# A change to a kernel

A Trainium2 kernel in raw Bass. Each change is traced through the code before it is run; then its result is given, and at the end why.

## The inputs

From the reference program:

~~~python
kernel_name = 'mk_vit_tower_d2_tok_img768_r4_fd49d6'
~~~

The reference program's inputs, by name, type and shape:

~~~text
x: float32 [8, 3, 64, 64]
L0_tok_W0: float32 [64, 48]
L0_tok_b0: float32 [64]
L0_tok_W1: float32 [64, 192]
L0_tok_b1: float32 [64]
L0_tok_W2: float32 [64, 768]
L0_tok_b2: float32 [64]
L0_tok_Wf: float32 [192, 192]
L0_tok_bf: float32 [192]
L0_tok_idx0: int32 [4096]
L0_tok_idx1: int32 [1024]
L0_tok_idx2: int32 [256]
L0_attn_w_in: float32 [576, 192]
L0_attn_w_out: float32 [192, 192]
L0_ffn_router_w: float32 [8, 192]
L0_ffn_w1: float32 [8, 192, 768]
L0_ffn_w2: float32 [8, 768, 192]
L1_attn_W_attn: float32 [192, 576]
L1_attn_b_attn: float32 [576]
L1_attn_P_q: float32 [192, 96]
L1_attn_P_k: float32 [192, 96]
L1_attn_P_v: float32 [192, 96]
L1_attn_W_back: float32 [96, 192]
L1_attn_W_proj: float32 [192, 192]
L1_attn_b_proj: float32 [192]
L1_ffn_Wr: float32 [8, 192]
L1_ffn_W1: float32 [8, 768, 192]
L1_ffn_b1: float32 [8, 768]
L1_ffn_W2: float32 [8, 192, 768]
L1_ffn_b2: float32 [8, 192]
L1_ffn_sW1: float32 [768, 192]
L1_ffn_sb1: float32 [768]
L1_ffn_sW2: float32 [192, 768]
L1_ffn_sb2: float32 [192]
~~~

## The kernel

This version passes the check below. Parts that the changes do not touch are left out, as marked.

~~~python
import concourse.bass as bass
import numpy as np
from concourse import mybir
from contextlib import ExitStack
F32 = mybir.dt.float32
BF16 = mybir.dt.bfloat16
F16 = mybir.dt.float16
I32 = mybir.dt.int32
U32 = mybir.dt.uint32
U8 = mybir.dt.uint8
ALU = mybir.AluOpType
ACT = mybir.ActivationFunctionType
AX = mybir.AxisListType
B, CH, IMG = 8, 3, 64
S, D = 256, 192
T = B * S
P = 128
NT = T // P
DC = D // 2
GP = 16
EMB = 64
H = 12
# ... lines 23 to 25 left out
E, FF = 8, 768
FC = FF // P
# ... lines 28 to 34 left out
    def __init__(self, eng, sem, turn=None, each=0):
        self.eng, self.sem, self.n, self.turn, self.each = eng, sem, 0, turn, each
    def link(self, ins):
        self.n += 1
        ins.then_inc(self.sem, 1)
        self.eng.wait_ge(self.sem, self.n if self.turn is None else self.turn * self.each + self.n)
    def end(self):
        assert self.n == self.each
class Core:
    def __init__(self, nc, ctx):
        self.nc, self.ctx, self.sems, self.kept, self.done = nc, ctx, [], [], []
        self.h = self.sb("h", [P, NT, D], F32)
        self.ident = self.sb("ident", [P, P], F32)
        self.ident16 = self.sb("ident16", [P, P], F16)
        self.identb = self.sb("identb", [P, P], BF16)
# ... lines 50 to 54 left out
    def sb(self, name, shape, dt=F32, ctx=None, side="left"):
        return (ctx or self.ctx).enter_context(self.nc.sbuf_tensor(name, shape, dt, side=side))
    def ps(self, name, shape, dt=F32, ctx=None):
        return (ctx or self.ctx).enter_context(self.nc.psum_tensor(name, shape, dt))
    def sem(self, name):
        self.sems.append(self.nc.alloc_semaphore(name))
        return self.sems[-1]
    def lasting(self, name):
        self.kept.append(self.nc.alloc_semaphore(name))
# ... lines 64 to 71 left out
    def reuse_semaphores(self, last=False):
# ... lines 73 to 77 left out
MATRICES = ("m0_w1", "m0_w2", "m1_w1", "m1_w2", "sh_w1", "sh_w2")
class Weigher:
    def __init__(self, c, a, tag, first, last, ctx, buffers=3, stage=None, places=None, pieces=None, early=0, shared=0):
        self.c, self.a, self.first, self.last = c, a, first, last
# ... lines 82 to 92 left out
        rows, width = src.shape
        return self.places[self.place[n]][0:rows, 0:width], src, self.c.peaks[0:rows, m, e:e + 1]
    def load(self, sp, first=0, last=None):
        for n in range(first, len(self.pieces) if last is None else last):
# ... lines 97 to 99 left out
            dst, src, _ = self.piece(n)
# ... lines 101 to 103 left out
    def total(self, act, n):
        src, _, out = self.piece(n)
        self.wait_staged(act, n)
        act.activation(src, src, ACT.Abs, accum_out=out).then_inc(self.weighed, 1)
# ... lines 108 to 110 left out
        self.c.nc.vector.tensor_reduce(out, src, AX.X, ALU.max, apply_absolute_value=True)\
            .then_inc(self.weighed, 1)
    def in_turn(self, i, q):
        m, e = self.pieces[0][0], bass.ds(i * 2 + q, 1)
        rows, width = self.a[MATRICES[m]].shape[1:]
        return (self.stage[0:rows, q, 0:width], self.a[MATRICES[m]][e].rearrange("e r w -> (e r) w"),
                self.c.peaks[0:rows, m, e])
    def load_turn(self, sp, i):
        for q in range(2):
            if not isinstance(i, int) or i > 0:
                sp.wait_ge(self.weighed, i * 2 + q - 1)
            dst, src, _ = self.in_turn(i, q)
# ... lines 123 to 126 left out
        self.c.nc.vector.tensor_reduce(out, src, AX.X, ALU.max, apply_absolute_value=True)\
# ... lines 128 to 146 left out
class Pieces:
    WIDTH = (2 * FF, FC * D)
# ... lines 149 to 152 left out
    def __init__(self, c, a, ctx):
        self.c, self.a = c, a
        up, down = (2 * E * w for w in self.WIDTH)
        self.room = c.sb("m0_pieces", [P, up + down + 8 * FF], F16, ctx, side="right")
        self.w1 = self.room[:, 0:up].rearrange("p (r w) -> p r w", r=2)
        self.w2 = self.room[:, up:up + down].rearrange("p (r w) -> p r w", r=2)
# ... lines 159 to 167 left out
    def piece(self, n):
        e, down = n // 2, n % 2
        w = self.WIDTH[down]
        dst = (self.w1, self.w2)[down]
# ... lines 172 to 177 left out
        before = [m for m in range(n) if self.PLACE[m] == self.PLACE[n]]
# ... lines 179 to 182 left out
    def frame(self, act):
        ident = self.c.ident
# ... lines 185 to 187 left out
        act.activation(self.minus[:], self.c.ident16[:], ACT.Copy, scale=-1.0).then_inc(self.framed, 1)
# ... lines 189 to 204 left out
    def keep_low(self, act, n, banks):
        src, hi, lo, scale = self.piece(n)
        for i, at, w in self.thirds(n):
            act.wait_ge(self.differed, i + 1)
            act.activation(lo[:, at], banks[i % len(banks)][:, 0:w], ACT.Copy).then_inc(self.lowered, 1)
# ... lines 210 to 213 left out
class Projection:
# ... lines 215 to 221 left out
        self.top = c.sb("a0_top", [P, 8], F32, ctx)
# ... lines 223 to 238 left out
    def whole(self, dve, link, maxima):
        v, col = self.c.nc.vector, self.col
        link(v.tensor_scalar(self.sc[:, 0:2], maxima, 1e-8, 1.0 / QMAX, ALU.max, ALU.mult))
        link(v.reciprocal(self.sc[:, 2:4], self.sc[:, 0:2]))
        v.tensor_scalar(self.win, self.win, col["i_w"][0:DC], MAGIC, ALU.mult, ALU.add)
        link(v.tensor_scalar(self.wof, self.wof, col["i_wo"][0:DC], MAGIC, ALU.mult, ALU.add))
        v.tensor_scalar(self.wi, self.win, MAGIC, None, ALU.subtract)
# ... lines 246 to 252 stand in the diff
    st, sc, top, peak, col, wi = c.stats, proj.sc, proj.top, proj.peak, proj.col, proj.wi
    with ExitStack() as s:
# ... lines 255 to 281 stand in the diff
        sd = c.sb("ln0_sd", [P, 2, B], F32, s)
# ... lines 283 to 285 left out
        pt = c.ps("pt", [P, 4, 512], F32, s)
        po = c.ps("po", [P, 4, 512], F32, s)
        loaded, indexed, gathered1, gathered2 = (
# ... lines 289 to 312 stand in the diff
            return g if g < 4 else BANK[g - 4]
# ... lines 314 to 318 left out
        with nc.Block(no_gpsimd_drain=True) as block:
            @block.sync
            def _(sp):
                sp.dma_start(idx1[:], a["idx1"]).then_inc(indexed, 16)
                sp.dma_start(idx2[:], a["idx2"]).then_inc(indexed, 16)
# ... lines 324 to 329 stand in the diff
                                          (out, zero[:], D)):
                    sp.dma_start(dst[T:T + 2 * P].rearrange("(c p) d -> p c d", p=P),
                                 zeros.unsqueeze(1).to_broadcast([P, 2, width])).then_inc(cleared, 16)
                weigher.load(sp, 0, 6)
# ... lines 334 to 339 stand in the diff
                        sp.dma_start(scratch["qk0"].rearrange("(m p) (b a t) -> m a p b t", p=DC, a=2, t=P)[m, half],
# ... lines 341 to 352 left out
            def _(pool):
                pool.memset(zero[:], 0.0).then_inc(zeroed, 1)
                pool.wait_ge(indexed, 48)
                for j in range(8):
                    pool.indirect_dma_start(g1[:, j, :], None, a["p1"], bass.IndirectOffsetOnAxis(
                        ap=idx1[:, j:j + 1], axis=0)).then_inc(gathered1, 16)
# ... lines 359 to 365 stand in the diff
                            pool.wait_ge(*HOLDS[half * GP + j])
# ... lines 367 to 372 left out
            def _(pe):
# ... lines 374 to 381 stand in the diff
                                                       xn[:, half, b + j, k * DC:(k + 1) * DC], c.ident[:])
                    last.then_inc(xturned, 1)
                def project(i):
                    pe.wait_ge(xlow, 2 * i + 2)
                    for m in range(EACH):
                        n = i * EACH + m
# ... lines 388 to 394 stand in the diff
                                    last = nc.tensor.matmul(po[0:DC, n % 4, :], wi[:, k, m * DC:(m + 1) * DC],
                                                            xs[:, part, k, i * 512:(i + 1) * 512],
                                                            start=(k + part == 0), stop=(k + part == 2))
                        else:
                            for j in range(2):
                                t = 4 * i + 2 * (m - 4) + j
                                for k in range(2):
                                    for part in range(2):
                                        last = nc.tensor.matmul(po[:, n % 4, j * D:(j + 1) * D],
                                                                xs[:, part, k, t * P:(t + 1) * P],
# ... lines 405 to 498 stand in the diff
            @block.scalar
            def _(act):
# ... lines 501 to 509 left out
                def x_copy(g):
# ... lines 511 to 516 left out
                    last.then_inc(copied, 1)
                def take(i, m0, m1):
                    for m in range(m0, m1):
                        n = i * EACH + m
                        act.wait_ge(multiplied, n + 1)
                        if m < 4:
                            act.activation(qk_of(i, m), po[0:DC, n % 4, :].rearrange("p (b t) -> p b t", b=4), ACT.Copy,
                                           scale=1.0 / XS).then_inc(taken, 1)
# ... lines 525 to 561 stand in the diff
                    x_high(g + 1)
# ... lines 563 to 569 stand in the diff
                root(1)
# ... lines 571 to 585 left out
                act.activation(pad[:, 3:6, 0:S], raw[:, 3:6, 0:S], ACT.Identity, bias=magic[:, 1:2]).then_inc(lifted, 1)
                act.wait_ge(lifted, 2)
            @block.vector
            def _(dve):
                v = nc.vector
# ... lines 591 to 610 stand in the diff
                    v.tensor_scalar(rs[:, half], mv[:, half, :, 1], EPS, None, ALU.add).then_inc(spread, 1)
                    dve.wait_ge(rooted, half + 1)
                    link(v.reciprocal(rs[:, half], sd[:, half]))
                    for b in range(B):
                        v.tensor_scalar(xn[:, half, b, :], tiles[:, half, b, :], mv[:, half, b, 0:1],
                                        rs[:, half, b:b + 1], ALU.subtract, ALU.mult).then_inc(normed, 1)
                def x_low(g):
                    dve.wait_ge(xhigh, g + 1)
                    v.scalar_tensor_tensor(xs[:, 1, :, g * S:(g + 1) * S],
                                           pt[0:DC, bank_of(g), :].rearrange("p (k t) -> p k t", k=2), XS,
# ... lines 621 to 625 left out
                def peaks_of(i, m0, m1):
                    for m in range(m0, m1):
                        dve.wait_ge(taken, i * EACH + m + 1)
                        if m < 4:
                            last = v.tensor_reduce(mx[0:DC, m // 2, 2 * i + m % 2:2 * i + m % 2 + 1], qk_of(i, m),
                                                   AX.XY, ALU.max, apply_absolute_value=True)
                        else:
# ... lines 633 to 650 stand in the diff
                dve.wait_ge(gathered2, 16 * 2)
# ... lines 652 to 677 stand in the diff
# ... lines 678 to 685 left out
                v.tensor_reduce(top[:, 2:5], mx[:], AX.X, ALU.max).then_inc(peaked, 1)
# ... lines 687 to 699 left out
def attention0(c, a, scratch, out, proj, pieces, held):
    nc = c.nc
    RMAX, RABS = bass.bass_isa.ReduceOp.max, bass.bass_isa.ReduceOp.absmax
    sc, top, peak, room, wout, col = proj.sc, proj.top, proj.peak, proj.room, proj.wout, proj.col
    with ExitStack() as s:
# ... lines 705 to 707 left out
        vf = ctx0
# ... lines 709 to 718 left out
        with ExitStack() as s1:
# ... lines 720 to 739 left out
            weigher = Weigher(c, a, "a0n", 0, 4, lent, places=[early_w[:, n, :] for n in range(2)] +
# ... lines 741 to 747 left out
            NR, COUNT, LAST = 6, B * H * 2, 8
# ... lines 749 to 752 left out
            lg, rc, parts, rows, sel = (once[:, places[n]:places[n + 1]] for n in range(5))
            lg = lg.rearrange("p (b h t) -> p b h t", b=B, h=H)
            parts = parts.bitcast(BF16).rearrange("p (b t r h) -> p b t r h", b=B, t=2, r=NR)
            rows = rows[0:NR * H].bitcast(BF16).rearrange("r (b q) -> r b q", b=B)
            sel = sel[0:NR * H].bitcast(BF16).rearrange("r (h q) -> r h q", h=H)
            with ExitStack() as s2:
# ... lines 759 to 763 left out
                def score(pe, n, k, padded=None):
                    g, img = n % 3, k % B
                    if img < PADDED:
                        if img and padded:
                            pe.wait_ge(padded, 2 * img)
                        for qt in range(2):
                            for j in range(4):
                                r0, t0 = 32 * j, img * S
# ... lines 772 to 789 left out
                with nc.Block(no_gpsimd_drain=True) as block:
# ... lines 791 to 819 left out
                    def _(act):
                        def pad_image(img):
                            t0 = img * S
                            for r, name in enumerate(("f_q", "f_k")):
# ... lines 824 to 827 left out
                                act.activation(pad[:, 3 * r:3 * r + 3, t0:t0 + S], part, ACT.Identity,
                                               bias=magic[:, 1:2]).then_inc(padded, 1)
# ... lines 830 to 1001 left out
                measured, peaked, reduced = (c.sem(f"a0c_{n}") for n in ("measured", "peaked", "reduced"))
# ... lines 1003 to 1204 left out
                        def keep(b):
                            act.wait_ge(multiplied, b + 1)
                            act.activation(y[:, b % 2, (b // 2) * 512:(b // 2 + 1) * 512], py[:, b % 4, :],
                                           ACT.Copy).then_inc(ykept, 1)
# ... lines 1209 to 1335 left out
def experts(c, a, scratch, layer, total_d, prepared=None, following=None, back=None, pieces=None):
# ... lines 1337 to 1345 left out
    NV, PARTS = 4, 3
    xn_d = scratch["xn"]
    W = 2 * FF
    with ExitStack() as s:
        xT = c.sb(f"{L}_xT", [P, 3, T], F16, s)
        w1 = c.sb(f"{L}_w1", [P, 2, E * W], F16, s)[:] if layer else pieces.w1
        w2 = c.sb(f"{L}_w2", [P, 2, E * FC * D], F16, s)[:] if layer else pieces.w2
# ... lines 1353 to 1361 left out
        ones = c.sb(f"{L}_ones", [P, P], BF16, s) if layer else None
        xg = c.sb(f"{L}_xg", [P, 2, 2, ROW], F16, s)
        got = (c.sem(f"{L}f_got0"), c.sem(f"{L}f_got1"))
        based = c.sem(f"{L}_based")
# ... lines 1366 to 1579 left out
                    def keep(g):
                        act.wait_ge(turned, g + 1)
                        act.activation(xT[:, :, g * S:(g + 1) * S],
                                       ptx[:, g % 4, 0:3 * S].rearrange("p (k t) -> p k t", k=3), ACT.Copy)\
                           .then_inc(kept_a, 1)
# ... lines 1585 to 1656 left out
                    def keep(g):
                        dve.wait_ge(turned, g + 1)
                        v.tensor_copy(xT[:, :, g * S:(g + 1) * S],
                                      ptx[:, g % 4, 0:3 * S].rearrange("p (k t) -> p k t", k=3)).then_inc(kept_v, 1)
# ... lines 1661 to 1872 left out
                    def add(m):
                        pool.wait_ge(out, m + 1)
                        if m >= 1:
                            pool.wait_ge(stored[(m - 1) % 2], moved((m - 1) // 2, (m - 1) % 2))
                        for j, n in enumerate(columns(m)):
                            pool.indirect_dma_start(
                                total_d, bass.IndirectOffsetOnAxis(ap=token[:, n:n + 1], axis=0),
                                yo[:, m % 2, j, :], None, compute_op=ALU.add).then_inc(stored[m % 2], 16)
# ... lines 1881 to 2082 left out
        self.c, self.a, self.nc, self.pu, self.xT, self.b2, self.ones = c, a, c.nc, pu, xT, b2, ones
        self.stage = c.sb("sh_stage", [P, 2, 2 * FF], F32, ctx)
        self.w1 = c.sb("sh_w1", [P, 2, 2 * FF], F16, ctx)
        self.w2 = c.sb("sh_w2", [P, 2, FC * D], F16, ctx)
# ... lines 2087 to 2094 left out
        self.py = c.ps("sh_py", [P, 2, 512], F32, ctx)
# ... lines 2096 to 2128 left out
        parts = Chain(pool, self.split).link
        bias, mine, own, scale = self.bb[:, 0:D], self.bb[:, D:D + 1], self.bb[:, D + 1:D + 2], self.bb[:, D + 2:]
# ... lines 2131 to 2138 left out
        src, dst, scale = self.matrices[i]
# ... lines 2140 to 2142 left out
        src, dst, scale = self.matrices[i]
# ... lines 2144 to 2199 left out
    def add(self, dve, t):
        h = self.c.h
        dve.wait_ge(self.downed, t + 1)
        self.nc.vector.scalar_tensor_tensor(h[:, t, :], self.py[:, t % 2, 0:D], self.result_unit, h[:, t, :],
                                            ALU.mult, ALU.add).then_inc(self.added, 1)
class Halves:
    WIDTH = (2 * FF, FC * D)
    COUNT, FRONT, RAW, PARTS = 2 * E, 7, 4, 3
# ... lines 2208 to 2210 left out
        self.parts = c.sb("hv_parts", [P, self.PARTS, 2, 2 * FF], F16, ctx)
# ... lines 2212 to 2226 left out
        raw, parts, scale = self.tiles(n)
# ... lines 2228 to 2232 left out
        raw, parts, scale = self.tiles(n)
# ... lines 2234 to 2236 left out
        raw, parts, scale = self.tiles(n)
# ... lines 2238 to 2245 left out
class Folded:
    PARTS = 3
# ... lines 2248 to 2260 left out
        self.top = c.sb("a1_top", [P, 3], F32, ctx)
# ... lines 2262 to 2271 left out
        for dst, name in ((self.wa, "wa"), (self.pm, "pm"), (self.wb, "wb"), (self.wp, "wp"), (self.rowc, "rowc"),
                          (self.mask, "mask")):
# ... lines 2274 to 2276 left out
        rows = DC + m
# ... lines 2278 to 2316 left out
        link = Chain(dve, self.chain).link
# ... lines 2318 to 2343 left out
def attention1(c, a, scratch, weights, back):
    nc = c.nc
    PARTS = 3
    KS = PARTS * HD1
    VW = PARTS * HD1 + 1
    XS, DOWN, ROW = 4096.0, 2.0 ** -22, float(2 ** 15)
    PRODUCTS = ((0, 0), (0, 1), (1, 0))
    GROUPS = H // 4
    wo, rowc, mask, wch, wc1 = weights.wo, weights.rowc, weights.mask, weights.wch, weights.wc1
    vscale, sscale = weights.vscale, weights.sscale
    with ExitStack() as s:
# ... lines 2355 to 2358 left out
        with ExitStack() as s1:
# ... lines 2360 to 2543 left out
            with ExitStack() as s2:
# ... lines 2545 to 2700 left out
                raised, taken, high = ((c.sem(f"a1c_{n}0"), c.sem(f"a1c_{n}1")) for n in ("raised", "taken", "high"))
                mixed, lowered = ([c.sem(f"a1c_{n}{b}") for b in range(4)] for n in ("mixed", "lowered"))
                turns = B // 2
                with nc.Block(no_gpsimd_drain=True) as block:
# ... lines 2705 to 2777 left out
                    def _(dve):
# ... lines 2779 to 2805 left out
                        def turn(i):
                            for img in range(2):
                                v.tensor_copy(vnow[:, img], vp[:, bass.ds(i * 4 + 2 * img, 2), :, :])\
                                 .then_inc(copied, 1)
# ... lines 2810 to 2821 left out
        with ExitStack() as s1:
            cT = c.sb("a1_cT", [DK + 1, T], F32, s1)
            pt = c.ps("a1_ptt", [P, 4, 512], F32, s1)
            py = c.ps("a1_py", [P, 4, 512], F32, s1)
            turned, kept, multiplied, added, oneset, measured = (
                c.sem(f"a1o_{n}") for n in ("turned", "kept", "multiplied", "added", "oneset", "measured"))
            c.retire()
            with nc.Block(no_gpsimd_drain=True) as block:
                @block.tensor
                def _(pe):
                    for g in range(4):
# ... lines 2833 to 2836 left out
                        last.then_inc(turned, 1)
                    pe.wait_ge(oneset, 1)
                    for t in range(NT):
                        pe.wait_ge(kept, t // 4 + 1)
                        if t >= 4:
                            pe.wait_ge(added, t - 3)
# ... lines 2843 to 2845 left out
                def _(act):
                    for g in range(4):
                        act.wait_ge(turned, g + 1)
                        act.activation(cT[0:DK, g * 512:(g + 1) * 512], pt[0:DK, g, :], ACT.Copy).then_inc(kept, 1)
                @block.vector
                def _(dve):
                    nc.vector.memset(cT[DK:DK + 1, :], 1.0).then_inc(oneset, 1)
                    for t in range(NT):
                        dve.wait_ge(multiplied, t + 1)
                        nc.vector.tensor_tensor(c.h[:, t, :], py[:, t % 4, 0:D], c.h[:, t, :], ALU.add)\
                          .then_inc(added, 1)
                        if t >= 1:
                            dve.wait_ge(added, t)
                            nc.vector.bn_stats(c.stats[:, t - 1, :], c.h[:, t - 1, :])
                    dve.wait_ge(added, NT)
                    nc.vector.bn_stats(c.stats[:, NT - 1, :], c.h[:, NT - 1, :]).then_inc(measured, 1)
                    dve.wait_ge(measured, 1)
    return halves
def program(nc, a, out, scratch):
    with ExitStack() as ctx:
# ... lines 2866 to 2868 left out
        with ExitStack() as held:
            proj = Projection(c, a, held)
# ... lines 2871 to 2880 left out
        c.reuse_semaphores(last=True)
def interpolation(n_in, n_out):
    pos = np.clip((np.arange(n_out, dtype=np.float32) + np.float32(0.5)) * np.float32(n_in / n_out)
                  - np.float32(0.5), 0, n_in - 1).astype(np.float32)
    low = np.floor(pos).astype(np.int32)
    high = np.minimum(low + 1, n_in - 1)
    w = pos - low
    m = np.zeros((n_in, n_out), np.float32)
    np.add.at(m, (low, np.arange(n_out)), 1.0 - w)
    np.add.at(m, (high, np.arange(n_out)), w)
    return m
def layout(i):
# ... lines 2893 to 2895 left out
    f["p0"] = x.transpose(2, 3, 0, 1).reshape(4096, B * 3)
    f["p1"] = x.reshape(B, 3, 32, 2, 32, 2).transpose(2, 4, 0, 3, 5, 1).reshape(1024, B * 12)
    f["p2"] = x.reshape(B, 3, 16, 4, 16, 4).transpose(2, 4, 0, 3, 5, 1).reshape(256, B * 48)
# ... lines 2899 to 2912 stand in the diff
    f["w_in"] = i["L0_attn_w_in"].T.reshape(2, DC, 3 * D).transpose(1, 0, 2)
    f["w_out"] = i["L0_attn_w_out"].T.reshape(2, DC, D).transpose(1, 0, 2)
    f["sel6"] = np.broadcast_to(np.tile(np.eye(H), (6, 1))[:, :, None], (6 * H, H, P)).astype(bfloat16)
# ... lines 2916 to 2952 left out
    row = np.arange(P) % 32
# ... lines 2954 to 2974 left out
~~~

## The check

Each version is built for the chip and then run in the instruction-level simulator with its race detector on. The run must end, and the outputs must be finite and agree with the reference within bounds. A version can fail by a data race, a semaphore race, a deadlock, NaN or inf, wrong values, a read of memory that it has not written, or a refusal by the build. The simulator fills memory that was never written with NaN and refuses most reads of bytes that still belong to an earlier tile.

## Change 1, to the kernel above

~~~diff
--- before.py
+++ after.py
@@ -246,7 +246,6 @@
         v.tensor_scalar(self.wout[:], self.wof, MAGIC, None, ALU.subtract).then_inc(self.weighed, 1)
 def embed(c, a, scratch, out, proj, xnT, vf, views, scale_of, weigher):
     nc = c.nc
-    Z = 97
     XS = 4096.0
     EACH = 6
     xn, xs, qk, raw, pad, magic, early, rest = views
@@ -255,27 +254,29 @@
         idx0 = c.sb("idx0", [P, 2, GP], I32, s)
         idx1 = c.sb("idx1", [P, 8], I32, s)
         idx2 = c.sb("idx2", [P, 2], I32, s)
-        f0 = rest[0:48, 0:T].rearrange("p (a b t) -> p a b t", a=2, b=B)
+        lt = rest[:, 0:T].rearrange("p (a b t) -> p a b t", a=2, b=B)
         pixels = 2 * B * GP * CH
         g0 = rest[:, T:T + pixels].rearrange("p (a j f) -> p a j f", a=2, j=GP)
-        r0 = rest[:, T + pixels:T + 2 * pixels].rearrange("p (a b f) -> p a b f", a=2, b=B)
+        r0 = rest[:, T + pixels:T + pixels + 2 * B * EMB].rearrange("p (a b f) -> p a b f", a=2, b=B)
         views_of, at = [], 0
-        for parts, outer, inner in ((P, 8, B * 12), (P, 2, B * 48), (P, B, 8 * 12), (P, B, 2 * 48), (DC, B, P),
-                                    (DC, B, P), (Z, B, D)):
+        for parts, outer, inner in ((P, 8, B * 12), (P, 2, B * 48), (P, B, 8 * 12), (P, B, 2 * 48), (DC, 2, B * 64),
+                                    (DC, B, P)):
             views_of.append(early[0:parts, at:at + outer * inner].rearrange("p (n w) -> p n w", n=outer))
             at += outer * inner
-        g1, g2, r1, r2, f1, f2, z = views_of
-        w0 = c.sb("w0", [EMB, 48], F32, s)
-        w1 = c.sb("w1", [DC, 2, EMB], F32, s)
+        g1, g2, r1, r2, f1, f2 = views_of
+        w0 = c.sb("w0", [EMB, EMB], F32, s)
+        w1 = c.sb("w1", [EMB, 2, DC], F32, s)
         w2 = c.sb("w2", [DC, 8, EMB], F32, s)
-        wf = c.sb("wf", [EMB, 3, D], F32, s)
-        wz = c.sb("wz", [48, D], F32, s)
+        wfe = c.sb("wfe", [P, D], F32, s)
+        wfm = c.sb("wfm", [EMB + 1, D], F32, s)
+        w1f = c.sb("w1f", [DC, 2, D], F32, s)
         zero = c.sb("zero", [P, D], F32, s)
-        bl = c.sb("bl", [EMB, 3], F32, s)
-        bias = c.sb("bias", [Z, D], F32, s)
-        up = c.sb("up", [Z, S], F32, s)
-        o1 = c.sb("o1", [EMB, B * 64], F32, s)
-        o2 = c.sb("o2", [EMB, B * 16], F32, s)
+        bl = c.sb("bl", [P, 2], F32, s)
+        blw = c.sb("blw", [P, 2, P], F32, s)
+        zb = c.sb("zb", [P, D], F32, s)
+        up2 = c.sb("up2", [P, 2, 16], F32, s)
+        seg = c.sb("seg", [P, B, EMB], F32, s)
+        zz = vf[:].rearrange("p (b a) d -> p a b d", a=2)[:, 1]
         most = c.sb("tok_most", [2, 1], F32, s)
         wide = c.sb("tok_wide", [2, P], F32, s)
         mv = c.sb("ln0_mv", [P, 2, B, 2], F32, s)
@@ -289,24 +290,24 @@
             c.sem(n) for n in ("tok_loaded", "tok_indexed", "tok_gathered1", "tok_gathered2"))
         gathered0 = (c.sem("tok_gathered0a"), c.sem("tok_gathered0b"))
         ordered, zeroed, cleared = c.sem("tok_ordered"), c.sem("tok_zeroed"), c.sem("tok_cleared")
-        turned, kept, summed, biased, mixed, zkept, based, hkept, fused, added = (
-            c.sem(n) for n in ("tok_turned", "tok_kept", "tok_summed", "tok_biased", "tok_mixed", "tok_zkept",
-                               "tok_based", "tok_hkept", "tok_fused", "tok_added"))
-        folded, wkept, brow, zset, crossed, widened = (
-            c.sem(f"tok_{n}") for n in ("folded", "wkept", "brow", "zset", "crossed", "widened"))
+        turned, kept, summed, shifted, planted, mixed, zkept, hkept, fused, measured = (
+            c.sem(n) for n in ("tok_turned", "tok_kept", "tok_summed", "tok_shifted", "tok_planted", "tok_mixed",
+                               "tok_zkept", "tok_hkept", "tok_fused", "tok_measured"))
+        folded, wkept, sown, bkept, zset, crossed, widened, raised = (
+            c.sem(f"tok_{n}") for n in ("folded", "wkept", "sown", "bkept", "zset", "crossed", "widened", "raised"))
         chain = c.sem("tok_chain")
         (spread, rooted, normed, xturned, copied, xhigh, xlow, multiplied, taken, peaked, reduced, fixed,
          lifted) = (
             c.sem(f"a0p_{n}") for n in ("spread", "rooted", "normed", "xturned", "copied", "xhigh", "xlow",
                                         "multiplied", "taken", "peaked", "reduced", "fixed", "lifted"))
         put, spaced, warmed = c.sem("a0p_put"), c.sem("a0p_spaced"), c.sem("a0p_warmed")
-        consts = ((c.ident[:], "ident"), (w1[:], "W1"), (w2[:], "W2"), (wf[:], "Wf"), (bl[:], "bl"), (w0[:], "W0"),
-                  (up[:], "up"), (bias[Z - 1:Z, :], "bf"), (c.identb[:], "identb"), (c.ident16[:], "ident16"))
+        consts = ((w1[:], "W1"), (wfm[:], "Wfm"), (c.ident[:], "ident"), (bl[:], "bl"), (wfe[:], "Wfe"), (w0[:], "W0"),
+                  (w2[:], "W2"), (up2[:], "up2"), (c.identb[:], "identb"), (c.ident16[:], "ident16"))
         LOADS = 16 * len(consts)
         tiles = c.h[:].rearrange("p (b a) d -> p a b d", a=2)
         xnT_h = xnT[:].rearrange("p k (b a t) -> p k a b t", a=2, t=P)
         vf_h = vf[:].rearrange("p (b a) d -> p a b d", a=2)
-        BANK = (2, 3, 0, 1)
+        BANK = (1, 2, 3, 0)
         def pair(bank):
             return bank[:, 0:2 * D].rearrange("p (j d) -> p j d", j=2)
         def bank_of(g):
@@ -324,6 +325,10 @@
                 sp.dma_start(idx0[:], a["idx0"]).then_inc(indexed, 16)
                 for dst, name in consts:
                     sp.dma_start(dst, a[name]).then_inc(loaded, 16)
+                for half in range(2):
+                    for rows, first in ((slice(EMB, P), 0), (slice(0, EMB), 1)):
+                        sp.dma_start(lt[rows, half, first:B:2, :], a["up1"][:, half:half + 1, :]
+                                     .to_broadcast([EMB, B // 2, P])).then_inc(raised, 16)
                 proj.load(sp)
                 sp.wait_ge(zeroed, 1)
                 for dst, zeros, width in ((scratch["xn"], zero[:].bitcast(F16), 2 * D), (scratch["h"], zero[:], D),
@@ -334,6 +339,7 @@
                 sp.wait_ge(loaded, LOADS)
                 sp.wait_ge(cleared, 48)
                 sp.wait_ge(zset, 1)
+                sp.wait_ge(raised, 64)
                 for half in range(2):
                     for m in range(4):
                         sp.wait_ge(taken, 2 * half * EACH + m + 1)
@@ -359,7 +365,7 @@
                 for j in range(2):
                     pool.indirect_dma_start(g2[:, j, :], None, a["p2"], bass.IndirectOffsetOnAxis(
                         ap=idx2[:, j:j + 1], axis=0)).then_inc(gathered2, 16)
-                HOLDS = {6: (turned, 4), 10: (summed, 2), 20: (mixed, 4), 24: (turned, 6), 26: (fused, 4)}
+                HOLDS = {6: (turned, 4), 10: (summed, 1), 20: (mixed, 2), 26: (fused, 4)}
                 for half in range(2):
                     for j in range(GP):
                         if half * GP + j in HOLDS:
@@ -374,8 +380,6 @@
                 def turn_rows(g):
                     half, b = g // 4, 2 * (g % 4)
                     pe.wait_ge(normed, 2 * g + 2)
-                    if half:
-                        pe.wait_ge(added, g + 1)
                     for k in range(2):
                         for j in range(2):
                             last = nc.tensor.transpose(pt[0:DC, bank_of(g), k * S + j * P:k * S + (j + 1) * P],
@@ -388,7 +392,7 @@
                         if n >= 4:
                             pe.wait_ge(taken, n - 3)
                         else:
-                            pe.wait_ge(hkept, n + 5)
+                            pe.wait_ge(hkept, n + 1)
                         if m < 4:
                             for k in range(2):
                                 for part in range(2):
@@ -405,94 +409,88 @@
                                                                 wi[:, k, 2 * D:3 * D],
                                                                 start=(k + part == 0), stop=(k + part == 2))
                         last.then_inc(multiplied, 1)
-                def turn_pixels(half):
+                def turn_pixels(half, bank):
                     pe.wait_ge(ordered, 3 + half)
-                    for m in range(2):
-                        if half:
-                            pe.wait_ge(copied, m + 1)
-                        for k in range(4):
-                            last = nc.tensor.transpose(pt[0:48, m, k * P:(k + 1) * P], r0[:, half, 4 * m + k, :],
-                                                       c.ident[:])
-                        last.then_inc(turned, 1)
+                    for m in range(4):
+                        last = nc.tensor.transpose(bank[:, m * P:(m + 1) * P],
+                                                   r0[:, half, 2 * m:2 * m + 2, :].rearrange("p b f -> p (b f)"),
+                                                   c.ident[:])
+                    last.then_inc(turned, 1)
                 def fuse(half, m, bank):
-                    pe.wait_ge(kept, 5 + 2 * half + m // 2)
                     for j in range(2):
-                        last = nc.tensor.matmul(bank[:, j * D:(j + 1) * D], f0[:, half, 2 * m + j, :], wz[:],
+                        b = 2 * m + j
+                        last = nc.tensor.matmul(bank[:, j * D:(j + 1) * D], lt[:, half, b, :], zz[:, b, :],
                                                 start=True, stop=True)
                     last.then_inc(fused, 1)
                 pe.wait_ge(loaded, LOADS)
-                nc.tensor.matmul(po[0:48, 2, 0:D], w0[:], wf[:, 0, :], start=True, stop=True)
-                nc.tensor.matmul(po[Z - 1:Z, 3, 0:D], bl[:, 0:1], wf[:, 0, :], start=True, stop=True)\
+                for k in range(2):
+                    last = nc.tensor.matmul(po[0:DC, 2, k * D:(k + 1) * D], w1[:, k, :], wfm[0:EMB, :],
+                                            start=True, stop=True)
+                last.then_inc(folded, 1)
+                pe.wait_ge(sown, 1)
+                nc.tensor.matmul(po[:, 3, 0:D], blw[:, 0, :], wfe[:], start=True, stop=False)
+                nc.tensor.matmul(po[:, 3, 0:D], blw[0:EMB + 1, 1, :], wfm[:], start=False, stop=True)\
                   .then_inc(folded, 1)
                 pe.wait_ge(ordered, 1)
                 for n in range(2):
                     for k in range(4):
-                        b = 4 * n + k
-                        last = nc.tensor.transpose(pt[0:DC, n, k * P:(k + 1) * P], r1[:, b, :], c.ident[:])
+                        last = nc.tensor.transpose(pt[0:DC, n, (k ^ 1) * P:((k ^ 1) + 1) * P], r1[:, 4 * n + k, :],
+                                                   c.ident[:])
                     last.then_inc(turned, 1)
                 pe.wait_ge(ordered, 2)
                 for n in range(2):
                     for k in range(4):
-                        b = 4 * n + k
-                        last = nc.tensor.transpose(pt[0:DC, 2 + n, k * P:(k + 1) * P], r2[:, b, :], c.ident[:])
+                        last = nc.tensor.transpose(pt[0:DC, 2 + n, k * P:(k + 1) * P], r2[:, 4 * n + k, :], c.ident[:])
                     last.then_inc(turned, 1)
-                pe.wait_ge(kept, 2)
-                for j in range(2):
-                    last = nc.tensor.matmul(po[0:EMB, 0, :], w1[:, j, :], f1[:, :, j * 64:(j + 1) * 64],
-                                            start=(j == 0), stop=(j == 1))
-                last.then_inc(summed, 1)
+                pe.wait_ge(wkept, 1)
+                for m in range(4):
+                    if m % 2 == 0:
+                        pe.wait_ge(kept, m // 2 + 1)
+                    for k in range(2):
+                        last = nc.tensor.matmul(po[:, m // 2, (m % 2) * D:(m % 2 + 1) * D],
+                                                f1[:, k, 2 * m * 64:(2 * m + 2) * 64], w1f[:, k, :],
+                                                start=(k == 0), stop=(k == 1))
+                    if m % 2:
+                        last.then_inc(summed, 1)
                 pe.wait_ge(kept, 4)
                 for j in range(8):
-                    last = nc.tensor.matmul(po[0:EMB, 1, 0:P], w2[:, j, :], f2[:, :, j * 16:(j + 1) * 16],
+                    last = nc.tensor.matmul(po[EMB:P, 2, 0:P], w2[:, j, :], f2[:, :, j * 16:(j + 1) * 16],
                                             start=(j == 0), stop=(j == 7))
                 last.then_inc(summed, 1)
-                pe.wait_ge(wkept, 1)
                 pe.wait_ge(proj.peaked, 1)
-                nc.tensor.transpose(po[0:2, 2, 2 * P:3 * P], top[:, 0:2], c.ident[:]).then_inc(crossed, 1)
-                pe.wait_ge(biased, 2)
+                nc.tensor.transpose(po[0:2, 3, 2 * P:3 * P], top[:, 0:2], c.ident[:]).then_inc(crossed, 1)
+                pe.wait_ge(planted, 2)
+                for n in range(2):
+                    for k in range(4):
+                        r0_, j = EMB * (k % 2), k // 2
+                        last = nc.tensor.matmul(pt[r0_:r0_ + EMB, n, j * D:(j + 1) * D], seg[:, 4 * n + k, :], wfe[:],
+                                                start=True, stop=True)
+                    last.then_inc(mixed, 1)
+                pe.wait_ge(widened, 1)
+                nc.tensor.transpose(po[:, 3, 3 * P:3 * P + 2], wide[:], c.ident[0:2, 0:2]).then_inc(crossed, 1)
+                turn_pixels(0, pt[:, 2])
+                pe.wait_ge(raised, 64)
+                pe.wait_ge(kept, 5)
                 for m in range(4):
-                    for j in range(2):
-                        b = 2 * m + j
-                        nc.tensor.matmul(pt[0:EMB, m, j * D:(j + 1) * D], o1[:, b * 64:(b + 1) * 64], wf[:, 1, :],
-                                         start=True, stop=True)
-                        last = nc.tensor.matmul(pt[EMB:EMB + 16, m, j * D:(j + 1) * D], o2[:, b * 16:(b + 1) * 16],
-                                                wf[:, 2, :], start=True, stop=True)
-                    last.then_inc(mixed, 1)
-                    if m == 0:
-                        pe.wait_ge(widened, 1)
-                        nc.tensor.transpose(po[:, 2, 3 * P:3 * P + 2], wide[:], c.ident[0:2, 0:2])\
-                          .then_inc(crossed, 1)
-                pe.wait_ge(brow, 1)
-                def base(n):
-                    half, m = n // 4, n % 4
-                    if half:
-                        pe.wait_ge(added, m + 1)
-                    else:
-                        pe.wait_ge(zkept, m + 1)
-                    if n == 2:
+                    pe.wait_ge(shifted, m // 2 + 1)
+                    pe.wait_ge(zkept, m // 2 + 1)
+                    if m == 3:
+                        pe.wait_ge(bkept, 1)
                         pe.wait_ge(proj.weighed, 1)
-                    for j in range(2):
-                        last = nc.tensor.matmul(po[:, m, j * D:(j + 1) * D], up[:, half * P:(half + 1) * P],
-                                                z[:, 2 * m + j, :], start=True, stop=True)
-                    last.then_inc(based, 1)
-                for n in range(4):
-                    base(n)
-                turn_pixels(0)
-                for m in range(4):
-                    pe.wait_ge(hkept, m + 1)
                     fuse(0, m, po[:, m])
-                for n in range(4, 8):
-                    base(n)
                 for g in range(4):
                     turn_rows(g)
                 project(0)
-                turn_pixels(1)
+                pe.wait_ge(copied, 1)
+                turn_pixels(1, pt[:, 0])
+                pe.wait_ge(kept, 6)
                 for m in range(4):
-                    if m < 2:
+                    if m < 3:
                         pe.wait_ge(copied, BANK[m] + 1)
                     fuse(1, m, pt[:, BANK[m]])
                 project(1)
                 for g in range(4, 8):
+                    pe.wait_ge(hkept, g + 1)
                     turn_rows(g)
                 project(2)
                 project(3)
@@ -525,37 +523,41 @@
                         else:
                             act.activation(v_of(i, m - 4), pair(po[:, n % 4]), ACT.Copy, scale=1.0 / XS)\
                                .then_inc(taken, 1)
-                def pixels(half):
-                    for m in range(2):
-                        act.wait_ge(turned, 5 + 2 * half + m)
-                        act.activation(f0[:, half, 4 * m:4 * m + 4, :],
-                                       pt[0:48, m, :].rearrange("p (b t) -> p b t", b=4), ACT.Copy).then_inc(kept, 1)
+                def pixels(half, bank):
+                    act.wait_ge(turned, 5 + half)
+                    for first in range(2):
+                        rows = slice(first * EMB, (first + 1) * EMB)
+                        last = act.activation(lt[rows, half, first:B:2, :],
+                                              bank[rows, :].rearrange("p (b t) -> p b t", b=4), ACT.Copy)
+                    last.then_inc(kept, 1)
                 act.wait_ge(zeroed, 1)
                 act.activation(sd[:, 0], zero[:, 0:B], ACT.Sqrt).then_inc(warmed, 1)
                 act.wait_ge(folded, 1)
-                act.activation(wz[:], po[0:48, 2, 0:D], ACT.Copy).then_inc(wkept, 1)
-                for n, dst in enumerate((f1[:, 0:4, :], f1[:, 4:8, :], f2[:, 0:4, :], f2[:, 4:8, :])):
+                act.activation(w1f[:], pair(po[0:DC, 2]), ACT.Copy).then_inc(wkept, 1)
+                for n in range(2):
                     act.wait_ge(turned, n + 1)
-                    act.activation(dst, pt[0:DC, n, :].rearrange("p (b t) -> p b t", b=4), ACT.Copy)\
+                    act.activation(f1[:, :, 4 * n * 64:(4 * n + 4) * 64].rearrange("p k (b t) -> p b k t", t=64),
+                                   pt[0:DC, n, :].rearrange("p (b k t) -> p b k t", k=2, t=64), ACT.Copy)\
                        .then_inc(kept, 1)
                 for n in range(2):
+                    act.wait_ge(turned, n + 3)
+                    act.activation(f2[:, 4 * n:4 * n + 4, :], pt[0:DC, 2 + n, :].rearrange("p (b t) -> p b t", b=4),
+                                   ACT.Copy).then_inc(kept, 1)
+                for n in range(3):
                     weigher.total(act, n)
-                act.wait_ge(zset, 1)
+                for n in range(2):
+                    act.wait_ge(mixed, n + 1)
+                    for first in range(2):
+                        rows = slice(first * EMB, (first + 1) * EMB)
+                        last = act.activation(zz[rows, 4 * n + first:4 * n + 4:2, :], pair(pt[rows, n]), ACT.Copy)
+                    last.then_inc(zkept, 1)
+                def keep(half, m, bank):
+                    act.wait_ge(fused, 4 * half + m + 1)
+                    act.activation(tiles[:, half, 2 * m:2 * m + 2, :], pair(bank), ACT.Copy).then_inc(hkept, 1)
+                pixels(0, pt[:, 2])
                 for m in range(4):
-                    act.wait_ge(mixed, m + 1)
-                    act.activation(z[0:EMB + 16, 2 * m:2 * m + 2, :], pair(pt[0:EMB + 16, m]), ACT.Copy)\
-                       .then_inc(zkept, 1)
-                def keep_base(n):
-                    half, m = n // 4, n % 4
-                    act.wait_ge(based, n + 1)
-                    act.activation(tiles[:, half, 2 * m:2 * m + 2, :], pair(po[:, m]), ACT.Copy).then_inc(hkept, 1)
-                for n in range(4):
-                    keep_base(n)
-                pixels(0)
-                for n in range(2, 4):
-                    weigher.total(act, n)
-                for n in range(4, 8):
-                    keep_base(n)
+                    keep(0, m, po[:, m])
+                weigher.total(act, 3)
                 root(0)
                 for g in (0, 2):
                     x_high(g)
@@ -563,7 +565,9 @@
                     x_copy(g)
                     x_copy(g + 1)
                 take(0, 0, EACH)
-                pixels(1)
+                pixels(1, pt[:, 0])
+                for m in range(4):
+                    keep(1, m, pt[:, BANK[m]])
                 for n in range(4, 6):
                     weigher.total(act, n)
                 take(1, 0, 3)
@@ -591,20 +595,16 @@
                 link = Chain(dve, chain).link
                 def order_pixels(half):
                     dve.wait_ge(gathered0[half], 16 * GP)
-                    v.tensor_copy(r0[:, half].rearrange("p b (j f) -> p b j f", j=GP),
+                    v.tensor_copy(r0[:, half, :, 0:GP * CH].rearrange("p b (j f) -> p b j f", j=GP),
                                   g0[:, half].rearrange("p j (b f) -> p b j f", b=B)).then_inc(ordered, 1)
-                def add(half, m, bank):
-                    n = 4 * half + m
-                    dve.wait_ge(fused, n + 1)
-                    v.tensor_tensor(tiles[:, half, 2 * m:2 * m + 2, :], pair(bank),
-                                    tiles[:, half, 2 * m:2 * m + 2, :], ALU.add).then_inc(added, 1)
-                    dve.wait_ge(added, n + 1)
+                def measure(half, m):
+                    dve.wait_ge(hkept, 4 * half + m + 1)
                     for j in range(2):
                         t = 2 * (2 * m + j) + half
                         last = v.bn_stats(st[:, t, :], c.h[:, t, :])
-                    return last
-                def normalise(half, last):
-                    link(last)
+                    last.then_inc(measured, 1)
+                def normalise(half):
+                    dve.wait_ge(measured, 4 * half + 4)
                     for b in range(B):
                         last = v.bn_aggr(mv[:, half, b, :], st[:, 2 * b + half, :])
                     link(last)
@@ -633,18 +633,20 @@
                             last = v.tensor_reduce(mx[:, 2, 2 * i + m - 4:2 * i + m - 3], v_of(i, m - 4),
                                                    AX.XY, ALU.max, apply_absolute_value=True)
                     return last
-                link(v.memset(z[EMB:Z, :, :], 0.0))
+                v.memset(seg[EMB:P, :, 0:48], 0.0)
                 v.memset(mx[:], 0.0)
                 v.memset(magic[:, 0:1], MAGIC)
                 v.memset(magic[:, 1:2], -MAGIC)
                 v.memset(raw, 0.0)
                 v.memset(c.peaks[:], 0.0).then_inc(zset, 1)
                 dve.wait_ge(loaded, LOADS)
-                dve.wait_ge(folded, 1)
+                v.tensor_copy(blw[:], bl[:].unsqueeze(2).to_broadcast([P, 2, P])).then_inc(sown, 1)
+                v.tensor_copy(seg[0:EMB, :, :], w0[:].unsqueeze(1).to_broadcast([EMB, B, EMB])).then_inc(planted, 1)
+                for half in range(2):
+                    v.tensor_copy(r0[:, half, :, 48:64], up2[:, half:half + 1, :].to_broadcast([P, B, 16]))
+                dve.wait_ge(folded, 2)
+                v.tensor_copy(zb[:], po[:, 3, 0:D]).then_inc(bkept, 1)
                 dve.wait_ge(zset, 1)
-                row = [1, B, D]
-                v.tensor_tensor(z[Z - 1:Z, :, :], po[Z - 1:Z, 3, 0:D].unsqueeze(1).to_broadcast(row),
-                                bias[Z - 1:Z, :].unsqueeze(1).to_broadcast(row), ALU.add).then_inc(brow, 1)
                 dve.wait_ge(gathered1, 16 * 8)
                 v.tensor_copy(r1.rearrange("p b (j f) -> p b j f", j=8),
                               g1.rearrange("p j (b f) -> p b j f", b=B)).then_inc(ordered, 1)
@@ -652,26 +654,32 @@
                 v.tensor_copy(r2.rearrange("p b (j f) -> p b j f", j=2),
                               g2.rearrange("p j (b f) -> p b j f", b=B)).then_inc(ordered, 1)
                 proj.peaks(dve, link)
-                dve.wait_ge(summed, 1)
-                v.tensor_scalar(o1[:], po[0:EMB, 0, :], bl[:, 1:2], None, ALU.add).then_inc(biased, 1)
-                dve.wait_ge(summed, 2)
-                v.tensor_scalar(o2[:], po[0:EMB, 1, 0:P], bl[:, 2:3], None, ALU.add).then_inc(biased, 1)
+                dve.wait_ge(bkept, 1)
+                for n in range(2):
+                    dve.wait_ge(summed, n + 1)
+                    for rows, first in ((slice(0, EMB), 1), (slice(EMB, P), 0)):
+                        last = v.tensor_tensor(zz[rows, 4 * n + first:4 * n + 4:2, :], pair(po[rows, n]),
+                                               zb[rows].unsqueeze(1).to_broadcast([EMB, 2, D]), ALU.add)
+                    last.then_inc(shifted, 1)
+                dve.wait_ge(summed, 3)
+                v.tensor_copy(seg[EMB:P, :, 48:64], po[EMB:P, 2, 0:P].rearrange("p (b t) -> p b t", b=B))\
+                 .then_inc(planted, 1)
                 dve.wait_ge(crossed, 1)
-                link(v.tensor_reduce(most[:], po[0:2, 2, 2 * P:3 * P], AX.X, ALU.max))
+                link(v.tensor_reduce(most[:], po[0:2, 3, 2 * P:3 * P], AX.X, ALU.max))
                 v.tensor_copy(wide[:], most[:].to_broadcast([2, P])).then_inc(widened, 1)
                 dve.wait_ge(crossed, 2)
-                proj.whole(dve, link, po[:, 2, 3 * P:3 * P + 2])
+                proj.whole(dve, link, po[:, 3, 3 * P:3 * P + 2])
                 order_pixels(0)
                 for m in range(4):
-                    last = add(0, m, po[:, m])
-                normalise(0, last)
+                    measure(0, m)
+                normalise(0)
                 for g in range(4):
                     x_low(g)
                 order_pixels(1)
                 x_peak(0)
                 for m in range(4):
-                    last = add(1, m, pt[:, BANK[m]])
-                normalise(1, last)
+                    measure(1, m)
+                normalise(1)
                 peaks_of(0, 0, 3)
                 x_low(4)
                 x_low(5)
@@ -2899,14 +2907,16 @@
     f["idx0"] = i["L0_tok_idx0"].reshape(2, P, GP).transpose(1, 0, 2)
     f["idx1"] = i["L0_tok_idx1"].reshape(64, 2, 8).transpose(1, 0, 2).reshape(P, 8)
     f["idx2"] = i["L0_tok_idx2"].reshape(16, 8, 2).transpose(1, 0, 2).reshape(P, 2)
-    f["W0"] = i["L0_tok_W0"]
-    f["W1"] = i["L0_tok_W1"].T.reshape(2, DC, EMB).transpose(1, 0, 2)
+    f["W0"] = np.concatenate([i["L0_tok_W0"], np.zeros((EMB, 16), np.float32)], 1)
+    f["W1"] = i["L0_tok_W1"].reshape(EMB, 2, DC)
     f["W2"] = i["L0_tok_W2"].T.reshape(8, DC, EMB).transpose(1, 0, 2)
-    f["Wf"] = i["L0_tok_Wf"].T.reshape(3, EMB, D).transpose(1, 0, 2)
-    f["bl"] = np.stack([i["L0_tok_b0"], i["L0_tok_b1"], i["L0_tok_b2"]], 1)
-    f["bf"] = i["L0_tok_bf"][None]
-    f["up"] = np.concatenate([interpolation(64, S), interpolation(16, S), np.zeros((16, S), np.float32),
-                              np.ones((1, S), np.float32)], 0)
+    wf = i["L0_tok_Wf"].T.reshape(3, EMB, D)
+    f["Wfe"] = np.concatenate([wf[0], wf[2]], 0)
+    f["Wfm"] = np.concatenate([wf[1], i["L0_tok_bf"][None]], 0)
+    f["bl"] = np.stack([np.concatenate([i["L0_tok_b0"], i["L0_tok_b2"]]),
+                        np.concatenate([i["L0_tok_b1"], np.ones(1, np.float32), np.zeros(EMB - 1, np.float32)])], 1)
+    f["up1"] = interpolation(64, S).reshape(64, 2, P)
+    f["up2"] = interpolation(16, S).T.reshape(2, P, 16).transpose(1, 0, 2)
     f["ident"] = np.eye(P, dtype=np.float32)
     f["identb"] = np.eye(P, dtype=bfloat16)
     f["ident16"] = np.eye(P, dtype=np.float16)
~~~

### Trace

**Step 1. Hunks in order.**
- `Z` is removed.
- Views: `lt` [128,2,8,128] replaces `f0`; `r0` is now 64 wide; `f1` is [96,2,512]; `z` is gone. New tiles are `wfe`, `wfm`, `w1f`, `blw`, `zb`, `up2`, `seg`; `zz` aliases the odd tiles of `vf`.
- Semaphores: new `shifted`, `planted`, `measured`, `sown`, `bkept`, `raised`. New `consts`; `BANK=(1,2,3,0)`.
- SP: four `up1` DMAs into `lt`, and a wait on `raised` 64.
- Pool: new `HOLDS`.
- PE: `turn_rows` loses its `added` wait; `project` waits `hkept n+1`; folds, sums, mix, fuse are rewritten over po0-3 and pt0-3.
- ACT: new `pixels`, `w1f`, `f1`, `zz` copies, `keep`.
- DVE: `measure`, `normalise`, fills of `seg`, `blw`, `r0`, `zb`, shifts into `zz`.
- Host: `W0`, `W1`, `Wfe`, `Wfm`, `bl`, `up1`, `up2`.

**Step 2. Counts.** `turned`: r1 gives 1, 2; r2 gives 3, 4; pixels give 5, 6. `kept` follows the same numbering. `folded` reaches 2, `summed` 3, `mixed` 2, `planted` 2, `shifted` 2, `zkept` 2, `raised` 4×16=64; `fused`, `hkept`, `measured` reach 8. Every printed wait is within these totals. `ordered` still runs r1, r2, pixels 0, pixels 1.

**Step 3. Deadlock through HOLDS?** Gather 6 needs `turned` 4, gather 10 `summed` 1; both rest on `gathered1/2`, issued earlier. Gather 20 needs `mixed` 2, gather 26 `fused` 4; both belong to half 0, which needs only gathers 0-15. PE's `planted` 2 needs DVE's copy after `summed` 3, which PE has issued. `widened` needs `crossed` 1, issued before the mix. ACT `pixels(0)` precedes `keep(0)`, matching PE's `kept` 5 before `fuse`. Second half: PE `turn_pixels(1)`, ACT `pixels(1)` after `take(0)`, PE `fuse(1)`, ACT `keep(1)`, then `take(1)`. No cycle forms.

**Step 4. Values.** Even image b: `lt` rows 0:64 are pixels plus `up2`, rows 64:128 `up1`. `zz` even: ACT `first=0` writes rows 0:64 from `pt[0:64,n]`, images 4n, 4n+2 (k=0,2, `r0_=0`); DVE writes rows 64:128. Odd images are mirrored. The `k ^ 1` swap puts image 2m+1 in output rows 0:64 and 2m in rows 64:128, matching `(slice(0,EMB),1),(slice(EMB,P),0)`. `seg[:,b]^T wfe` gives rows 0:48 = W0ᵀWf0, rows 48:64 = o2·Wf2. The bias sum is added to the `up1` rows, whose interpolation columns sum to 1. The algebra agrees.

**Step 5. PSUM groups.** In po bank `m//2`, the group for odd m starts after the group for even m has stopped; the Trainium skill, "PSUM — Partial Sum Buffer", states that a first matmul clears bits, not data, so the finished columns survive. The po3 group's second matmul has K=65 and M=128, same quadrants and columns. `blw[0:65,1]` and `wfm` [65,192] both start at partition 0.

**Step 6. PSUM banks, first half.**
- po2: ACT's `w1f` read gives `wkept`; PE waits it before the `summed` 3 write. `fuse(0,2)` follows `planted` 2.
- po0/po1: `fuse` waits `shifted`.
- po3: the transpose into `po[0:2,3,256:384]` comes with no `bkept` wait. Does DVE's `zb` read of po3 precede it? PE waited `ordered` 1, given by a DVE copy issued after the `zb` copy, and `proj.peaked`, later still. The DVE queue is FIFO, and this is a read before another engine's write, so the later completion covers it. The second transpose waits `widened`, after the linked reduce. `fuse(0,3)` waits `proj.weighed`.
- pt0/pt1 mix writes follow `kept` 4; pt2 `turn_pixels(0)` likewise.
- `turn_rows(0..3)` into pt0-3 follows `normed`, which rests on `hkept` 4, after `zkept` and `kept` 5.

**Step 7. PSUM banks, second half.** `turn_pixels(1)` writes pt0 after `copied` 1; the wait inside `x_copy` is left out. `fuse(1,m)` uses banks 1,2,3,0: m=0..2 wait `copied` 2,3,4; bank 0 waits `kept` 6. `turn_rows(g)` for g=4..7 uses `BANK[g-4]` after `hkept g+1`, the copy out of that bank. `project(0)` writes po n after `hkept n+1`. All closed.

**Step 8. The alias `zz` on `vf`.** `fuse(1)` reads the odd tiles of `vf`. The body of `v_of` is left out; SP's `2*half*EACH` shows i=0,1 belong to half 0, and `take(2)` follows `keep(1)` on ACT. On the printed lines the odd tiles are overwritten only after `fused` 8. The dtype of `vf` is not printed.

**Step 9. New DVE neighbours, `seg` and `blw`.** `memset(seg[EMB:P,:,0:48])` is followed by `wait_ge(zset,1)`. `seg[0:64]` covers 64 columns, `W0` being padded. `seg[64:128,:,48:64]` comes from po2. Every byte is written once and `planted` 2 follows all three. `blw` is read after `sown`. `zb` is read on DVE after `wait_ge(bkept,1)`, which closes that same-engine read-after-write. `bn_aggr` follows `measured`.

**Step 10. `r0[:, half, :, 48:64]`.** The two copies carry no increment. PE reads them after `ordered` 3+half, given by a later DVE instruction writing the disjoint columns 0:48. Between them DVE executes `link` waits on later instructions, and the queue is FIFO. The passing code's `whole` already shows increments only on the last instruction of a run, but the closing fact is the in-order DVE queue together with `ordered`. `r0` grows by 256 elements within `rest`; the size of `rest` is left out.

**Step 11. `lt`.** The DMAs write rows 64:128 for even images and 0:64 for odd; ACT's `pixels` writes the complement. Bytes are disjoint. PE waits `raised` 64, the full count of four DMAs. The source broadcast has step 0 in a middle dimension; the Trainium skill, "DMA: Bandwidth & Descriptors", allows a repeating source. Later reuse of `rest` lies in lines left out; SP itself waits `raised`.

**Step 12. Removed waits.** With `z` goes ACT's `wait_ge(zset,1)`. ACT's `weigher.total(act,0..2)` writes `c.peaks` through `accum_out`, and DVE's `memset(c.peaks)` gives `zset`. In the passing code totals 0, 1 already stood before that wait, so the order must come from elsewhere: ACT waits `turned` 1, PE waited `ordered` 1, and DVE passed `wait_ge(zset,1)` before that copy. The chain remains. `magic` is covered by the same chain.

**Step 13. Legality.** The shift reads `po[rows]` and `zb[rows]`: one PSUM input, same start partition. Matmul outputs start at partition 0 or 64 with M=64. The transpose input `r0[:,half,2m:2m+2,:]` merges to 128 contiguous columns. `w2` output `po[64:128,2,0:128]` fits one bank. ACT's `f1` pattern has three free dimensions. `early` use shrinks by the 1536 of `z`. New SBUF tiles add about 2+1+1.5+0.75×3 KiB and lose `wf`, `o1`, `o2`, `up`, `bias`, `wz`; growth is near zero.

**Step 14. Forecast.** No printed line yields a race, cycle, unwritten read or illegal operand. The riskiest new access is PE's transpose into po3 beside DVE's `zb` read, closed by `pe.wait_ge(ordered, 1)`; next is the `zz` alias, closed by `keep(1)` preceding `take(2)`. Folding W1 into Wf changes only fp32 rounding ahead of quantisation. A pass is expected.

Verdict before the run: it passes the check (chance of passing: 66 in 100).

### Result

The version passed the check. It also gave the right result on a Trainium2 chip.

## Why change 1 passed

A near version failed with a data race:

~~~text
PsumBankConflict: PSUM bank conflict (core 0): Activation READ(po) and the earlier DVE READ(po) both use PSUM bank 4, partitions 0-31, and nothing orders them: the earlier instruction is DVE instruction #32 and engine Activation is only synchronized with DVE instructions through #30.
Prior Instruction I-788 : DVE BNStats out=[dt.float32@stats_set+12:[[96, 128], [1, 6]]] in=[dt.float32@po_set+192:[[2048, 128], [1, 192]]]  update:S[tok_measured]++1
Current Instruction I-608 : ACT Activation wait:S[tok_fused]>=1 out=[dt.float32@h_set:[[3072, 128], [384, 2], [1, 192]]] in=[dt.float32@po_set:[[2048, 128], [1, 384]], 0, 1, 0] func=ActivationFunctionType.Copy  update:S[tok_hkept]++1
~~~

From that version to this one:

~~~diff
--- before.py
+++ after.py
@@ -492,5 +492,4 @@
                 for g in range(4, 8):
                     pe.wait_ge(hkept, g + 1)
-                    pe.wait_ge(measured, g + 1)
                     turn_rows(g)
                 project(2)
@@ -599,8 +598,9 @@
                     v.tensor_copy(r0[:, half, :, 0:GP * CH].rearrange("p b (j f) -> p b j f", j=GP),
                                   g0[:, half].rearrange("p j (b f) -> p b j f", b=B)).then_inc(ordered, 1)
-                def measure(half, m, bank):
-                    dve.wait_ge(fused, 4 * half + m + 1)
+                def measure(half, m):
+                    dve.wait_ge(hkept, 4 * half + m + 1)
                     for j in range(2):
-                        last = v.bn_stats(st[:, 2 * (2 * m + j) + half, :], bank[:, j * D:(j + 1) * D])
+                        t = 2 * (2 * m + j) + half
+                        last = v.bn_stats(st[:, t, :], c.h[:, t, :])
                     last.then_inc(measured, 1)
                 def normalise(half):
@@ -613,6 +613,4 @@
                     link(v.reciprocal(rs[:, half], sd[:, half]))
                     for b in range(B):
-                        if b % 2 == 0:
-                            dve.wait_ge(hkept, 4 * half + b // 2 + 1)
                         v.tensor_scalar(xn[:, half, b, :], tiles[:, half, b, :], mv[:, half, b, 0:1],
                                         rs[:, half, b:b + 1], ALU.subtract, ALU.mult).then_inc(normed, 1)
@@ -674,5 +672,5 @@
                 order_pixels(0)
                 for m in range(4):
-                    measure(0, m, po[:, m])
+                    measure(0, m)
                 normalise(0)
                 for g in range(4):
@@ -681,5 +679,5 @@
                 x_peak(0)
                 for m in range(4):
-                    measure(1, m, pt[:, BANK[m]])
+                    measure(1, m)
                 normalise(1)
                 peaks_of(0, 0, 3)
~~~

`fuse` leaves each pair of tiles in one PSUM bank, and both ACT's `keep` and DVE's `measure` need them.

In the near version `measure` had `dve.wait_ge(fused, 4 * half + m + 1)` and read `bank[:, j * D:(j + 1) * D]`, while `keep` waited on the same `fused` count and read `pair(bank)`. Neither waited for the other.

The message names this pair. I-788 is the `bn_stats` at `po_set+192` (j=1) that increments `tok_measured`. I-608 is the copy into `h` after `tok_fused>=1`. That is half 0, m=0, `po[:, 0]`.

The rule comes from the message, and the Trainium skill, "PSUM — Partial Sum Buffer", agrees: two engines on one bank and quadrant at once collide, reads against reads included, and the readers can get wrong data.

In this version `measure` has `dve.wait_ge(hkept, 4 * half + m + 1)` and reads `c.h[:, t, :]` in SBUF. ACT is the only reader of each fused result, and that wait orders its write of `h` before the statistics. The near call `measure(1, m, pt[:, BANK[m]])` had the same form; the message does not name it.

In the kernel before the change only DVE's `add` read a fused result; its `bn_stats` also read `c.h`, and in half 0 `pe.wait_ge(hkept, m + 1)` put ACT's read of the base before `fuse`.

The trace in hindsight. Steps 6 and 7 decided it by ordering the PE writes into each bank. They never asked whether ACT and DVE read one fused bank together. The closing line, `measure` reading `c.h` after `hkept`, appears only as "rests on `hkept` 4", and step 14 ranked other accesses as riskiest.

Step 13 is false in "start at partition 0 or 64 with M=64": the fold into `po[0:DC, 2]` has M=96, and the bias, the `f1` sums and `fuse` have M=128.

Step 6 is also wrong in "po0/po1: `fuse` waits `shifted`" for po1: `fuse(0, 1, po[:, 1])` waits only for `shifted` 1, while DVE's read of po1 ends with `shifted` 2. The earlier `pe.wait_ge(planted, 2)`, given by a later DVE instruction, is what covers it.

Steps 7 (`x_copy`), 8 (`v_of`, `take(2)`, the dtype of `vf`), 10 (size of `rest`) and 11 (its later reuse) rested on left-out lines. The pass settles these for the check, as it does the queue-order argument of steps 6 and 10.

To carry over. When a change gives a matmul result in PSUM two consumers on different engines, check that one waits on the other or reads its SBUF copy. A shared wait on the producer's semaphore does not keep two reads of one bank and quadrant apart.
